# A change to a kernel

A Trainium2 kernel in Tile for eight cores. Each change is traced through the code before it is run; then its result is given, and at the end why.

## The inputs

From the reference program:

~~~python
kernel_name = 'mk_macaron_d2_jaxref_r8_b50540'
~~~

The reference program's inputs, by name, type and shape, before any split over the cores:

~~~text
L0_attn_x: bfloat16 [4, 1024, 128]
L0_attn_w_q: bfloat16 [128, 128]
L0_attn_w_k: bfloat16 [128, 32]
L0_attn_w_v: bfloat16 [128, 32]
L0_attn_w_o: bfloat16 [128, 128]
L0_ffn_W_r: bfloat16 [128, 128]
L0_ffn_W_k: bfloat16 [128, 128]
L0_ffn_W_v: bfloat16 [128, 128]
L0_ffn_mu_r: bfloat16 [128]
L0_ffn_mu_k: bfloat16 [128]
L1_attn_W_in: bfloat16 [128, 128]
L1_attn_b_in: bfloat16 [128]
L1_attn_log_A: bfloat16 [128]
L1_attn_B_vec: bfloat16 [128]
L1_attn_C: bfloat16 [128, 128]
L1_attn_D: bfloat16 [128]
L1_ffn_gate_w: bfloat16 [8, 128]
L1_ffn_expert_gate: bfloat16 [8, 352, 128]
L1_ffn_expert_up: bfloat16 [8, 352, 128]
L1_ffn_expert_down: bfloat16 [8, 128, 352]
L1_ffn_shared_gate: bfloat16 [352, 128]
L1_ffn_shared_up: bfloat16 [352, 128]
L1_ffn_shared_down: bfloat16 [128, 352]
~~~

## The kernel

This version passes the check below. Parts that the changes do not touch are left out, as marked.

~~~python
import ml_dtypes
import numpy as np
from concourse import bass, mybir
F32 = mybir.dt.float32
F16 = mybir.dt.float16
BF16 = mybir.dt.bfloat16
I32 = mybir.dt.int32
ALU = mybir.AluOpType
ACT = mybir.ActivationFunctionType
AX = mybir.AxisListType
ENG = mybir.EngineType
GROUPS = [list(range(8))]
CS = (128, 128, 96)
KONE = 64.0
# ... lines 15 to 34 left out
def _run(gen):
    for _ in gen:
        pass
def _mix(main, chain, lead=0, per=1):
    for _ in range(lead):
        next(chain, None)
    for _ in main:
        for _ in range(per):
            next(chain, None)
    _run(chain)
def kernel(tc, ins, outs):
    nc = tc.nc
    x_in = ins["L0_attn_x"]
# ... lines 48 to 56 left out
    pid = nc.sync.partition_id()
    par = pid % 2
    own0 = par * 512
    COMPUTE = {ENG.PE, ENG.Activation, ENG.DVE, ENG.Pool}
    def tiles2(ap, hb):
        return ap[:, hb * 256:(hb + 1) * 256].rearrange("d (p t) -> d t p", t=2)
    def half(ap, n=2):
        return ap.rearrange("d (p t) -> d t p", t=n)
    def HS(hb):
        return slice(2 * hb, 2 * hb + 2)
    def CO(hb):
        return slice(256 * hb, 256 * hb + 256)
    with tc.sbuf_pool(name="cst", bufs=1) as C, tc.sbuf_pool(name="wk", bufs=2) as W:
        xa = C.tile([128, 4, 128], BF16, name="xa")
        xh = C.tile([1, 128], BF16, name="xh")
        core = C.tile([128, 16], F32, name="core")
        rope = C.tile([128, 4, 16], F32, name="rope")
        eyeh = C.tile([128, 128], F16, name="eyeh")
        eyeb = C.tile([128, 128], BF16, name="eyeb")
        osel = C.tile([128, 36], F32, name="osel")
        sel = C.tile([8, 1024], F16, name="sel")
        mus = C.tile([2, 128], BF16, name="mus")
        rows = C.tile([12, 128], BF16, name="rows")
        nat = C.tile([128, 5, 128], BF16, name="nat")
        wq = C.tile([128, 352], BF16, name="wq")
        wo = C.tile([128, 128], BF16, name="wo")
        gn = C.tile([88, 2, 4, 128], BF16, name="gn")
        un = C.tile([88, 2, 4, 128], BF16, name="un")
        dn = C.tile([128, 2, 352], BF16, name="dn")
        def tokens(t0):
            return bass.ds(own0 + t0, 256)
# ... lines 88 to 96 stand in the diff
        nc.sync.dma_start(out=core[:], in_=core_d[bass.ds(pid * 128, 128), :])
        nc.sync.dma_start(out=wq[:, 0:128], in_=ins["L0_attn_w_q"][:, :])
        nc.sync.dma_start(out=wq[:, 128:160], in_=ins["L0_attn_w_k"][:, :])
        nc.sync.dma_start(out=wq[:, 320:352], in_=ins["L0_attn_w_v"][:, :])
        for hb in range(2):
            nc.sync.dma_start(out=rope[:, HS(hb), :], in_=rope_d[tokens(256 * hb), :].rearrange("(p t) d -> p t d", t=2))
        for dst, ex in ((gn, "L1_ffn_expert_gate"), (un, "L1_ffn_expert_up")):
            nc.sync.dma_start(out=dst[:, 1, :, :], in_=ins[ex][bass.ds(pid, 1), :, :].rearrange("e (c p) d -> p (e c) d", p=88))
        nc.sync.dma_start(out=dn[:, 1, :], in_=ins["L1_ffn_expert_down"][bass.ds(pid, 1), :, :].rearrange("e p h -> p (e h)"))
        for dst, sh in ((gn, "L1_ffn_shared_gate"), (un, "L1_ffn_shared_up")):
# ... lines 107 to 111 left out
        nc.sync.dma_start(out=nat[:, 3, :], in_=ins["L1_attn_W_in"][:, :])
        nc.sync.dma_start(out=nat[:, 4, :], in_=ins["L1_attn_C"][:, :])
        w_in, w_c = nat[:, 3, :], nat[:, 4, :]
        neg = C.tile([128, 8], F32, name="neg")
        q_exp = C.tile([128, 4, 512], F16, name="q_exp")
# ... lines 117 to 129 stand in the diff
        omu = C.tile([128, 2], F32, name="omu")
        fw = C.tile([128, 4, 128], F16, name="fw")
# ... lines 132 to 143 stand in the diff
            ve = W.tile([128, n], F32, name="ve", tag="ve%d" % n)
            rs = W.tile([128, n], F32, name="rs", tag="rs%d" % n, bufs=3)
            R = slice(0, rows_)
            for i in range(n):
                nc.vector.bn_stats(out=st[R, i, :], in_=x[:, i, :])
            for i in range(n):
                nc.vector.bn_aggr(out=mv[R, i, :], in_=st[R, i, :])
            nc.vector.tensor_scalar(out=ve[R, :], in0=mv[R, :, 1], scalar1=1e-5, scalar2=None, op0=ALU.add)
            nc.gpsimd.tensor_tensor(out=rs[R, :], in0=ve[R, :], in1=neg[R, 0:n], op=ALU.pow)
            return mv, rs
# ... lines 154 to 193 stand in the diff
            nc.vector.scalar_tensor_tensor(out=xo.rearrange("p t d -> p (t d)"), in0=a[:], scalar=0.25, in1=x.rearrange("p t d -> p (t d)"), op0=ALU.mult, op1=ALU.add)
            yield
# ... lines 196 to 202 stand in the diff
        kvo = C.tile([128, 4, 64], F16, name="kvo")
        wsh = C.tile([128, 1088], BF16, name="wsh")
        wsend = C.tile([128, 1088], BF16, name="wsend")
        wall = C.tile([128, 8, 1088], BF16, name="wall")
        negA = C.tile([128, 1], F32, name="negA")
        bB = C.tile([128, 1], F32, name="bB")
        diagD = C.tile([128, 128], F16, name="diagD")
        zer = C.tile([128, 512], F32, name="zer")
# ... lines 211 to 303 stand in the diff
                    pg = alloc([128, 352], BF16, "pg")
                    for c in range(4):
# ... lines 306 to 342 stand in the diff
                for g in range(4):
                    for j in range(4):
                        sm = P.tile([128, 2, 512], F32, name="sm", tag="sm", bufs=2)
                        for h in range(2):
                            nc.tensor.matmul(sm[:, h, :], lhsT=qT[32 * g:32 * g + 32, i, j * 128:(j + 1) * 128], rhs=kT[32 * g:32 * g + 32, 4 * h:4 * h + 4, :].rearrange("p t k -> p (t k)"), start=True, stop=True, tile_position=(32 * g, 0))
                        nc.vector.reduce_max(out=nm[:, j, g:g + 1], in_=sm[:].rearrange("p h k -> p (h k)"), axis=AX.X)
                nc.vector.tensor_scalar(out=q_exp[:, i, :].rearrange("p (j g c) -> p j g c", j=4, g=4)[:, :, :, 8:9], in0=nm[:].unsqueeze(3), scalar1=-1.0 / KONE, scalar2=None, op0=ALU.mult)
            for i in range(4):
                pqt = P.tile([128, 512], F16, name="pqx", tag="pqx", bufs=2)
                for j in range(4):
                    nc.tensor.transpose(pqt[:, j * 128:(j + 1) * 128], q_exp[:, i, j * 128:(j + 1) * 128], eyeh[:])
                nc.vector.tensor_copy(out=qT[:, i, :], in_=pqt[:])
        def rest(guarded, M):
            x2 = M.tile([128, 4, 128], F32, name="x2")
# ... lines 357 to 363 stand in the diff
            hse = M.tile([128, 2], F32, name="hse")
            hl = M.tile([128, 512], F32, name="hl")
            hf = M.tile([128, 512], F16, name="hf")
            x5T = M.tile([128, 512], F16, name="x5T")
            def post(i, po, alloc):
                ob = W.tile([128, 512], F32, name="ob", tag="ob")
                nc.vector.tensor_copy(out=ob[:], in_=po[:])
                yield
                pot = alloc([128, 4, 36], F32, "pot")
                for j in range(4):
                    nc.tensor.matmul(pot[:, j, :], lhsT=ob[:, j * 128:(j + 1) * 128], rhs=osel[:], start=True, stop=True)
                    if j < 3:
                        yield
                potv = pot[:].rearrange("p j (g c) -> p g j c", g=4)
                rc = W.tile([128, 4, 4, 1], F32, name="rc", tag="rc")
                nc.vector.reciprocal(out=rc[:], in_=potv[:, :, :, 8:9])
                on = W.tile([128, 4, 4, 8], F16, name="on", tag="on")
                nc.vector.tensor_tensor(out=on[:], in0=potv[:, :, :, 0:8], in1=rc[:].to_broadcast([128, 4, 4, 8]), op=ALU.mult)
                if not guarded:
                    sm = W.tile([128, 4, 4, 1], F32, name="smc", tag="smc")
                    nc.vector.tensor_copy(out=sm[:], in_=potv[:, :, :, 8:9])
                yield
                pon = alloc([128, 128], F16, "pon")
                nc.tensor.transpose(pon[:], on[:].rearrange("p g j e -> p (g j e)"), eyeh[:])
                onT = W.tile([128, 128], F16, name="onT", tag="onT")
                nc.vector.tensor_copy(out=onT[:], in_=pon[:])
                yield
                pax = alloc([128, 128], F32, "pax")
                nc.tensor.matmul(pax[:], lhsT=onT[:], rhs=wo[:], start=True, stop=True)
                nc.vector.tensor_tensor(out=x2[:, i, :], in0=pax[:], in1=x1[:, i, :], op=ALU.add)
                if not guarded:
                    o1 = W.tile([128, 16], F32, name="o1", tag="o1")
                    o2 = W.tile([128, 16], F32, name="o2", tag="o2")
                    smv = sm[:].rearrange("p g j c -> p (g j c)")
                    nc.gpsimd.tensor_scalar(out=o1[:], in0=smv, scalar1=1e-30, scalar2=None, op0=ALU.is_ge)
                    nc.gpsimd.tensor_scalar(out=o2[:], in0=smv, scalar1=1e30, scalar2=None, op0=ALU.is_le)
                    nc.gpsimd.tensor_tensor(out=o1[:], in0=o1[:], in1=o2[:], op=ALU.mult)
                    nc.vector.tensor_reduce(out=okc[:, i:i + 1], in_=o1[:], op=ALU.min, axis=AX.X)
                yield
# ... lines 403 to 414 stand in the diff
                        (recv,) = cc.sems
                        cc.remote_dma_broadcast_einops(hal[:], hs[:], remote_sem=recv, repeat="R p f -> S p R f")
                        cc.wait_inc(recv, 16, acquire=[hal[:]])
                    yield
# ... lines 419 to 429 stand in the diff
                for i in range(2):
                    nc.vector.tensor_scalar(out=xc[:, i, :], in0=x[:, 2 * hb + i, :], scalar1=mv[:, i, 0:1], scalar2=None, op0=ALU.subtract)
                yield
# ... lines 433 to 436 left out
                for i in range(2):
                    nc.vector.scalar_tensor_tensor(out=lot[:, i, :], in0=xc[:, i, :], scalar=rs[:, i:i + 1], in1=hit[:, i, :], op0=ALU.mult, op1=ALU.subtract)
                hi = W.tile([128, 256], F16, name="hi", tag="hi")
                lo = W.tile([128, 256], F16, name="lo", tag="lo")
                xs = W.tile([128, 8, 256], F16, name="xs", tag="xs")
                st["hi"], st["xs"] = hi, xs
# ... lines 443 to 456 stand in the diff
                m8 = W.tile([128, 2, 8], F32, name="m8", tag="m8")
                lg = W.tile([128, 2, 8], F32, name="lg", tag="lg")
                nc.vector.tensor_copy(out=lg[:], in_=pl[:])
# ... lines 460 to 480 left out
                nc.vector.tensor_tensor(out=cb[:], in0=em[:], in1=zs[:].unsqueeze(2).to_broadcast([128, 2, 8]), op=ALU.mult)
                yield
                pc = alloc([8, 256], F16, "pc")
# ... lines 484 to 490 stand in the diff
                    pb = alloc([128, 2, 256], F32, "pb")
                    for k in range(2):
# ... lines 493 to 502 stand in the diff
                H = HS(hb)
                hi, xs = st["hi"], st["xs"]
                groups = []
                for e in range(9):
                    groups.append([(e, 0), (e, 1)])
# ... lines 508 to 512 left out
                hhs = {}
                def up(gi):
                    gr = groups[gi]
                    n, w = CS[gr[0][1]], 256 * len(gr)
                    pg = PG.tile([128, 512], F32, name="pgate", tag="g", bufs=2)
                    pu = PG.tile([128, 512], F32, name="pup", tag="u", bufs=3)
# ... lines 519 to 526 left out
                    for k, (e, c) in enumerate(gr):
                        if 1 <= e <= 2:
                            v = hh[0:n, k * 256:(k + 1) * 256]
                            nc.gpsimd.tensor_tensor(out=v, in0=v, in1=st["wb0"][0:n, e - 1, :], op=ALU.mult)
                    hhs[gi] = hh
                def down(gi):
# ... lines 533 to 539 stand in the diff
                for gi in range(G + D):
                    if gi < G:
                        up(gi)
                    if gi >= D:
                        down(gi - D)
                    yield
# ... lines 546 to 556 stand in the diff
            def ssm_state():
                nc.vector.tensor_copy(out=hse[:, 0:1], in_=hl[:, 511:512])
                nc.vector.tensor_reduce(out=hse[:, 1:2], in_=okc[:], op=ALU.min, axis=AX.X)
                with tc.collective(replica_groups=GROUPS, shared_outs=[hst[:]], sems=1) as cc:
                    (recv,) = cc.sems
                    cc.remote_dma_broadcast_einops(hst[:], hse[:], remote_sem=recv, repeat="R p f -> S p R f")
                    cc.wait_inc(recv, 16, acquire=[hst[:]])
                hj2 = W.tile([128, 8], F32, name="hj2")
                hin = W.tile([128, 1], F32, name="hin")
                nc.vector.scalar_tensor_tensor(out=hj2[:], in0=hst[:, :, 0], scalar=1.0, in1=core[:, 8:16], op0=ALU.mult, op1=ALU.mult, accum_out=hin[:])
                return hin
            def ssm_out(hb, hin, alloc):
                nc.vector.scalar_tensor_tensor(out=hf[:, CO(hb)], in0=Apw[:, CO(hb)], scalar=hin[:], in1=hl[:, CO(hb)], op0=ALU.mult, op1=ALU.add)
# ... lines 570 to 580 stand in the diff
            with tc.psum_pool(name="pa", bufs=1, reuse_waits="tile") as PA:
                def ba(shape, dt, name):
                    return PA.tile(shape, dt, name=name, tag="bk", bufs=2)
                def S(n):
                    i, kt = steps[n]
                    for hp in range(2):
                        sc[n, hp] = PA.tile([128, 2, 512], F32, name="s2", tag="s2", bufs=3)
# ... lines 588 to 590 left out
                def E(n):
                    for hp in range(2):
                        pe[n, hp] = W.tile([128, 2, 512], BF16, name="pe", tag="pe", bufs=6)
                        nc.scalar.activation(pe[n, hp][:], sc[n, hp][:], ACT.Exp, scale=scale)
                def AV(n):
                    i, kt = steps[n]
                    if kt == 0:
# ... lines 598 to 614 stand in the diff
                def chain(i, alloc):
                    yield from post(i, po[i], alloc)
# ... lines 617 to 655 stand in the diff
                _run(ssm_in(1, bm))
                hin = ssm_state()
                _run(ssm_out(0, hin, bm))
                _run(ssm_out(1, hin, bm))
                pa_, pb_ = moe_prep(x5, 0, bm, st2A), moe_prep(x5, 1, bm, st2B)
# ... lines 661 to 682 left out
                def emit(hb):
                    with tc.collective(replica_groups=GROUPS, shared_outs=[every[hb][:]], sems=1) as cc:
                        (recv,) = cc.sems
                        cc.remote_dma_broadcast_einops(every[hb][:], ob6[hb][:].rearrange("p t d -> p (t d)"), remote_sem=recv, repeat="R p f -> S p R f")
                        cc.wait_inc(recv, 16, acquire=[every[hb][:]])
                    for r in range(2):
                        eng = nc.sync if (hb == 0 or r == 0) else nc.scalar
# ... lines 690 to 703 left out
~~~

## The check

Each version is built for the chip and then run in the instruction-level simulator with its race detector on. The run must end, and the outputs must be finite and agree with the reference within bounds. A version can fail by a data race, a semaphore race, a deadlock, NaN or inf, wrong values, a read of memory that it has not written, or a refusal by the build. The simulator fills memory that was never written with NaN and refuses most reads of bytes that still belong to an earlier tile. Tile gives a tile its slot at its first write; tiles of one tag take their slots in the order in which the code first writes them, while other ready work may be reordered; a deadlock over slots is found when the kernel is built. The race detector takes semaphore waits and drains, with what follows from them, as order. Queue order serves between TensorE's matmuls and transposes, except in the row-tile case below; on another engine it does not order a compute instruction's write after an earlier compute instruction's read, whatever the distance. It also counts as data races, when nothing orders them, two engines on one PSUM bank and 32-partition quadrant, reads included; two matmuls from different row tiles of one tiling mode into one bank and quadrant; and two Pool instructions in which different Q7 cores both read or both write the same 16 partitions, the cores being counted from each operand's start partition. A wait on an engine's compute instruction covers its earlier compute instructions. Most reads of SBUF or PSUM bytes last written under another tensor's name are refused, padding included.

## Change 1, to the kernel above

~~~diff
--- before.py
+++ after.py
@@ -88,9 +88,9 @@
         nc.scalar.dma_start(out=eyeh[:], in_=eyeh_d[:, :])
         nc.scalar.dma_start(out=nat[:, 1, :], in_=ins["L0_ffn_W_k"][:, :])
         nc.scalar.dma_start(out=nat[:, 0, :], in_=ins["L0_ffn_W_r"][:, :])
+        nc.gpsimd.dma_start(out=xh[:], in_=x_in[0, 511:512, :])
         nc.gpsimd.dma_start(out=mus[0:1, :], in_=ins["L0_ffn_mu_r"][:].unsqueeze(0))
         nc.gpsimd.dma_start(out=mus[1:2, :], in_=ins["L0_ffn_mu_k"][:].unsqueeze(0))
-        nc.gpsimd.dma_start(out=xh[:], in_=x_in[0, 511:512, :])
         for hb in range(2):
             nc.sync.dma_start(out=xa[:, HS(hb), :], in_=x_in[0, tokens(256 * hb), :].rearrange("(p t) d -> p t d", t=2))
         nc.scalar.dma_start(out=nat[:, 2, :], in_=ins["L0_ffn_W_v"][:, :])
@@ -117,13 +117,6 @@
         k_exp = C.tile([128, 8, 128], F16, name="k_exp")
         v_aug = C.tile([128, 8, 4, 32], F16, name="v_aug")
         warm = C.tile([128, 1], F32, name="warm")
-        nc.vector.memset(neg[:], -0.5)
-        nc.scalar.activation(warm[:], neg[:, 0:1], ACT.Exp)
-        for t_ in (q_exp, k_exp, v_aug):
-            nc.vector.memset(t_[:], 0.0)
-        nc.vector.memset(k_exp[:].rearrange("p t (g c) -> p t g c", g=4)[:, :, :, 8:9], KONE)
-        nc.vector.memset(v_aug[:, :, :, 8:9], 1.0)
-        nc.vector.tensor_copy(out=eyeb[:], in_=eyeh[:])
         vecs = C.tile([128, 4], F32, name="vecs")
         gateT = C.tile([128, 8], BF16, name="gateT")
         mu = C.tile([128, 2], F32, name="mu")
@@ -132,12 +125,6 @@
         wv = C.tile([128, 128], BF16, name="wv")
         wsrc = wq[:, 0:160].rearrange("p (h two f) -> p h two f", two=2, f=4)
         wdst = wq[:, 160:320].rearrange("p (h two f) -> p h two f", two=2, f=4)
-        def weave(dst, src, eng=None):
-            o, i = dst.rearrange("d (p t) -> d p t", t=2), src.rearrange("d (t p) -> d p t", t=2)
-            if eng is None:
-                nc.vector.tensor_copy(out=o, in_=i)
-            else:
-                eng.copy(out=o, in_=i)
         def ln_stats(x, n, rows_=128):
             st = W.tile([128, n, 6], F32, name="st", tag="st%d" % n)
             mv = W.tile([128, n, 2], F32, name="mv", tag="mv%d" % n, bufs=3)
@@ -154,40 +141,39 @@
         def ln_apply(dst, x, mv, rs, n):
             for i in range(n):
                 nc.vector.tensor_scalar(out=dst[:, i, :], in0=x[:, i, :], scalar1=mv[:, i, 0:1], scalar2=rs[:, i:i + 1], op0=ALU.subtract, op1=ALU.mult)
-        def ln_T(x, dstT, alloc, eng=None):
+        def ln_T(x, dstT, alloc, swap=False):
             mv, rs = ln_stats(x, 2)
             yield
             xn = W.tile([128, 2, 128], F16, name="xn", tag="xn")
             ln_apply(xn, x, mv, rs, 2)
             pt = alloc([128, 256], F16, "pt")
             for i in range(2):
-                nc.tensor.transpose(pt[:, i * 128:(i + 1) * 128], xn[:, i, :], eyeh[:])
+                k = 1 - i if swap else i
+                nc.tensor.transpose(pt[:, k * 128:(k + 1) * 128], xn[:, i, :], eyeh[:])
             yield
-            weave(dstT, pt[:], eng)
+            nc.vector.tensor_copy(out=dstT, in_=pt[:])
             yield
-        def ffn0(xT, hb, x, xo, alloc):
-            c0 = 256 * hb
-            pk = alloc([128, 2, 256], F32, "pk")
-            nc.tensor.matmul(pk[:, 0, :], lhsT=fw[:, 2, :], rhs=xT[:, c0 + 1:c0 + 257], start=True, stop=False)
-            nc.tensor.matmul(pk[:, 0, :], lhsT=fw[:, 3, :], rhs=xT[:, c0:c0 + 256], start=False, stop=True)
+        def ffn0(xT, x, xo, alloc):
+            pk = alloc([128, 256], F32, "pk")
+            nc.tensor.matmul(pk[:], lhsT=fw[:, 2, :], rhs=xT[:, 1:257], start=True, stop=False)
+            nc.tensor.matmul(pk[:, 0:128], lhsT=fw[:, 3, :], rhs=xT[:, 129:257], start=False, stop=False)
+            nc.tensor.matmul(pk[:, 128:256], lhsT=fw[:, 3, :], rhs=xT[:, 0:128], start=False, stop=True)
+            ka = W.tile([128, 256], F16, name="ka", tag="ka")
             rk = W.tile([128, 256], F32, name="rk", tag="rk")
-            nc.scalar.activation(rk[:], pk[:, 0, :], ACT.Relu)
+            nc.vector.tensor_scalar(out=rk[:], in0=pk[:], scalar1=0.0, scalar2=None, op0=ALU.max)
+            nc.vector.tensor_tensor(out=ka[:], in0=rk[:], in1=rk[:], op=ALU.mult)
             yield
             pr_ = alloc([128, 256], F32, "pr")
-            cur, prv = tiles2(xT[:, 1:513], hb), tiles2(xT[:, 0:512], hb)
-            for i in range(2):
+            for i, (cur, prv) in enumerate(((129, 0), (1, 129))):
                 o = pr_[:, i * 128:(i + 1) * 128]
-                nc.tensor.matmul(o, lhsT=cur[:, i, :], rhs=fw[:, 0, :], start=True, stop=False)
-                nc.tensor.matmul(o, lhsT=prv[:, i, :], rhs=fw[:, 1, :], start=False, stop=True)
+                nc.tensor.matmul(o, lhsT=xT[:, cur:cur + 128], rhs=fw[:, 0, :], start=True, stop=False)
+                nc.tensor.matmul(o, lhsT=xT[:, prv:prv + 128], rhs=fw[:, 1, :], start=False, stop=True)
             th = W.tile([128, 256], F32, name="th", tag="th")
             nc.scalar.activation(th[:], pr_[:], ACT.Tanh, scale=0.5)
-            ka = W.tile([128, 256], F16, name="ka", tag="ka")
-            nc.vector.tensor_tensor(out=ka[:], in0=pk[:, 0, :], in1=rk[:], op=ALU.mult)
             yield
             pkv = alloc([128, 256], F32, "pkv")
-            kav = half(ka[:])
             for i in range(2):
-                nc.tensor.matmul(pkv[:, i * 128:(i + 1) * 128], lhsT=kav[:, i, :], rhs=wv[:], start=True, stop=True)
+                nc.tensor.matmul(pkv[:, i * 128:(i + 1) * 128], lhsT=ka[:, (1 - i) * 128:(2 - i) * 128], rhs=wv[:], start=True, stop=True)
             yield
             a = W.tile([128, 256], F32, name="fa", tag="fa")
             nc.vector.scalar_tensor_tensor(out=a[:], in0=th[:], scalar=1.0, in1=pkv[:], op0=ALU.add, op1=ALU.mult)
@@ -196,7 +182,7 @@
         x1 = C.tile([128, 4, 128], F32, name="x1")
         kT = C.tile([128, 8, 128], F16, name="kT")
         qT = C.tile([128, 4, 512], F16, name="qT")
-        xT = C.tile([128, 513], F16, name="xT")
+        xT = C.tile([128, 2, 258], F16, name="xT")
         xT2 = C.tile([128, 512], F16, name="xT2")
         kvs = C.tile([128, 4, 64], F16, name="kvs")
         kva = C.tile([128, 8, 256], F16, name="kva")
@@ -211,93 +197,52 @@
         Apw = C.tile([128, 512], F32, name="Apw")
         okc = C.tile([128, 4], F32, name="okc")
         flag = C.tile([1, 1], I32, name="flag")
-        with tc.psum_pool(name="pp", bufs=1) as P0, tc.manual_schedule(engines=COMPUTE):
-            def b0(shape, dt, name):
-                return P0.tile(shape, dt, name=name, tag="b0", bufs=8)
-            lnA = ln_T(xa[:, HS(0), :], xT[:, 1:257], b0)
-            lnB = ln_T(xa[:, HS(1), :], xT[:, 257:513], b0)
-            next(lnA)
-            pm = b0([128, 2], BF16, "pm")
-            nc.tensor.transpose(pm[:], mus[:], eyeb[0:2, 0:2])
-            pw = b0([128, 3, 128], BF16, "pw")
-            for i in (1, 0, 2):
-                nc.tensor.transpose(pw[:, i, :], nat[:, i, :], eyeb[:])
-            nc.vector.tensor_copy(out=mu[:], in_=pm[:])
-            nc.vector.tensor_scalar(out=omu[:], in0=mu[:], scalar1=-1.0, scalar2=1.0, op0=ALU.mult, op1=ALU.add)
-            for i in (1, 0):
-                nc.scalar.activation(fw[:, 2 * i, :], pw[:, i, :], ACT.Copy, scale=mu[:, i:i + 1])
-                nc.scalar.activation(fw[:, 2 * i + 1, :], pw[:, i, :], ACT.Copy, scale=omu[:, i:i + 1])
-            nc.scalar.copy(out=wv[:], in_=pw[:, 2, :])
-            mvh, rsh = ln_stats(xh[:].unsqueeze(1), 1, rows_=1)
-            next(lnB)
-            next(lnA)
-            rsm = W.tile([1, 1], F32, name="rsm")
-            nc.vector.tensor_tensor(out=rsm[:], in0=rsh[0:1, 0:1], in1=core[0:1, 0:1], op=ALU.mult)
-            xnh = W.tile([1, 128], F16, name="xnh")
-            nc.vector.tensor_scalar(out=xnh[:], in0=xh[:], scalar1=mvh[0:1, 0, 0:1], scalar2=rsm[:], op0=ALU.subtract, op1=ALU.mult)
-            pth = b0([128, 2], F16, "pth")
-            nc.tensor.transpose(pth[:, 0:1], xnh[:], eyeh[0:1, 0:1])
-            next(lnA)
-            nc.vector.tensor_copy(out=xT[:, 0:1], in_=pth[:, 0:1])
-            next(lnB)
-            nc.gpsimd.tensor_copy(out=wdst[:, :, 0, :], in_=wsrc[:, :, 1, :])
-            nc.gpsimd.tensor_copy(out=wdst[:, :, 1, :], in_=wsrc[:, :, 0, :])
-            for i, n in enumerate(["L1_attn_b_in", "L1_attn_log_A", "L1_attn_B_vec", "L1_attn_D"]):
-                nc.gpsimd.dma_start(out=rows[i:i + 1, :], in_=ins[n][:].unsqueeze(0))
-            nc.gpsimd.dma_start(out=rows[4:12, :], in_=ins["L1_ffn_gate_w"][:, :])
-            def front(hb):
-                H = HS(hb)
-                yield from ffn0(xT, hb, xa[:, H, :], x1[:, H, :], b0)
-                yield from ln_T(x1[:, H, :], xT2[:, CO(hb)], b0)
-                lv = tiles2(xT2, hb)
-                pq = {}
-                for i in range(2):
-                    pq[i] = b0([128, 352], F32, "pq")
-                    nc.tensor.matmul(pq[i][:], lhsT=lv[:, i, :], rhs=wq[:], start=True, stop=True)
-                yield
-                for i in range(2):
-                    t = 2 * hb + i
-                    p = pq[i]
-                    A = W.tile([128, 160], F32, name="rA", tag="rA")
-                    B = W.tile([128, 160], F32, name="rB", tag="rB")
-                    cosb = rope[:, t, 0:8].unsqueeze(1).to_broadcast([128, 20, 8])
-                    sinb = rope[:, t, 8:16].unsqueeze(1).to_broadcast([128, 20, 8])
-                    nc.vector.tensor_tensor(out=A[:].rearrange("p (h e) -> p h e", e=8), in0=p[:, 0:160].rearrange("p (h e) -> p h e", e=8), in1=cosb, op=ALU.mult)
-                    nc.vector.tensor_tensor(out=B[:].rearrange("p (h e) -> p h e", e=8), in0=p[:, 160:320].rearrange("p (h e) -> p h e", e=8), in1=sinb, op=ALU.mult)
-                    nc.scalar.copy(out=kvs[:, t, 32:64], in_=p[:, 320:352])
-                    nc.vector.tensor_tensor(out=kvs[:, t, 0:32], in0=A[:, 128:160], in1=B[:, 128:160], op=ALU.add)
-                    nc.gpsimd.tensor_copy(out=k_exp[:, t, :].rearrange("p (g c) -> p g c", g=4)[:, :, 0:8], in_=kvs[:, t, 0:32].rearrange("p (g e) -> p g e", g=4))
-                    qd = q_exp[:, t, :].rearrange("p (j g c) -> p g j c", j=4, g=4)[:, :, :, 0:8]
-                    nc.vector.tensor_tensor(out=qd, in0=A[:, 0:128].rearrange("p (g j e) -> p g j e", g=4, j=4), in1=B[:, 0:128].rearrange("p (g j e) -> p g j e", g=4, j=4), op=ALU.add)
-                    if i == 0:
-                        yield
-                pkt = b0([128, 256], F16, "pkt")
-                for i in range(2):
-                    nc.tensor.transpose(pkt[:, i * 128:(i + 1) * 128], k_exp[:, 2 * hb + i, :], eyeh[:])
-                nc.scalar.copy(out=kT[:, H, :], in_=pkt[:].rearrange("p (t k) -> p t k", t=2))
-                nc.gpsimd.tensor_copy(out=v_aug[:, H, :, 0:8], in_=kvs[:, H, 32:64].rearrange("p t (g e) -> p t g e", g=4))
-                yield
-                for i in range(2):
-                    pqt = b0([128, 512], F16, "pqt")
-                    for j in range(4):
-                        nc.tensor.transpose(pqt[:, j * 128:(j + 1) * 128], q_exp[:, 2 * hb + i, j * 128:(j + 1) * 128], eyeh[:])
-                    if i == 0:
-                        nc.vector.tensor_copy(out=qT[:, 2 * hb + i, :], in_=pqt[:])
-                    else:
-                        nc.scalar.copy(out=qT[:, 2 * hb + i, :], in_=pqt[:])
-                    yield
-            fA, fB = front(0), front(1)
-            next(fA)
-            next(fA)
-            next(lnB)
-            for _ in range(20):
-                next(fA, None)
-                next(fB, None)
-            with tc.collective(replica_groups=GROUPS, shared_outs=[kva[:]], sems=1) as cc:
-                (recv,) = cc.sems
-                cc.remote_dma_broadcast_einops(kva[:], kvs[:].rearrange("p t f -> p (t f)"), remote_sem=recv, repeat="R p f -> S p R f")
-                cc.wait_inc(recv, 16, acquire=[kva[:]])
-            nc.sync.dma_start(out=kvo[:].rearrange("p t f -> p (t f)"), in_=kva[:, bass.ds((pid // 2) * 2 + (1 - par), 1), :].rearrange("p r f -> p (r f)"))
+        def front(hb, alloc):
+            H = HS(hb)
+            yield from ffn0(xT[:, hb, 0:257], xa[:, H, :], x1[:, H, :], alloc)
+            yield from ln_T(x1[:, H, :], xT2[:, CO(hb)], alloc)
+            pq = {}
+            for i in range(2):
+                pq[i] = alloc([128, 352], F32, "pq")
+                nc.tensor.matmul(pq[i][:], lhsT=xT2[:, (2 * hb + i) * 128:(2 * hb + i + 1) * 128], rhs=wq[:], start=True, stop=True)
+                if hb:
+                    yield from qkv_tile(hb, i, pq[i])
+            if hb == 0:
+                yield
+                for i in range(2):
+                    yield from qkv_tile(hb, i, pq[i])
+        def qkv_tile(hb, i, p):
+            t = 2 * hb + i
+            A = W.tile([128, 160], F32, name="rA", tag="rA")
+            B = W.tile([128, 160], F32, name="rB", tag="rB")
+            cosb = rope[:, t, 0:8].unsqueeze(1).to_broadcast([128, 20, 8])
+            sinb = rope[:, t, 8:16].unsqueeze(1).to_broadcast([128, 20, 8])
+            nc.vector.tensor_tensor(out=A[:].rearrange("p (h e) -> p h e", e=8), in0=p[:, 0:160].rearrange("p (h e) -> p h e", e=8), in1=cosb, op=ALU.mult)
+            nc.vector.tensor_tensor(out=B[:].rearrange("p (h e) -> p h e", e=8), in0=p[:, 160:320].rearrange("p (h e) -> p h e", e=8), in1=sinb, op=ALU.mult)
+            if hb == 0:
+                nc.scalar.copy(out=kvs[:, t, 32:64], in_=p[:, 320:352])
+            else:
+                nc.vector.tensor_copy(out=kvs[:, t, 32:64], in_=p[:, 320:352])
+            nc.vector.tensor_tensor(out=kvs[:, t, 0:32], in0=A[:, 128:160], in1=B[:, 128:160], op=ALU.add)
+            nc.gpsimd.tensor_copy(out=k_exp[:, t, :].rearrange("p (g c) -> p g c", g=4)[:, :, 0:8], in_=kvs[:, t, 0:32].rearrange("p (g e) -> p g e", g=4))
+            nc.gpsimd.tensor_copy(out=v_aug[:, t, :, 0:8], in_=kvs[:, t, 32:64].rearrange("p (g e) -> p g e", g=4))
+            qd = q_exp[:, t, :].rearrange("p (j g c) -> p g j c", j=4, g=4)[:, :, :, 0:8]
+            nc.vector.tensor_tensor(out=qd, in0=A[:, 0:128].rearrange("p (g j e) -> p g j e", g=4, j=4), in1=B[:, 0:128].rearrange("p (g j e) -> p g j e", g=4, j=4), op=ALU.add)
+            yield
+        def keys(ts, alloc, eng):
+            pkt = alloc([128, 512], F16, "pkt")
+            for n, t in enumerate(ts):
+                nc.tensor.transpose(pkt[:, n * 128:(n + 1) * 128], k_exp[:, t, :], eyeh[:])
+            o, i_ = kT[:, ts[0]:ts[-1] + 1, :].rearrange("p t k -> p (t k)"), pkt[:, 0:128 * len(ts)]
+            if eng is nc.scalar:
+                eng.copy(out=o, in_=i_)
+            else:
+                eng.tensor_copy(out=o, in_=i_)
+        def queries(t, alloc):
+            pqt = alloc([128, 512], F16, "pqt")
+            for j in range(4):
+                nc.tensor.transpose(pqt[:, j * 128:(j + 1) * 128], q_exp[:, t, j * 128:(j + 1) * 128], eyeh[:])
+            nc.vector.tensor_copy(out=qT[:, t, :], in_=pqt[:])
         def w_own(alloc):
             for e, dst in ((1, wsend), (0, wsh)):
                 for k, src in ((0, gn), (1, un)):
@@ -306,37 +251,105 @@
                         nc.tensor.transpose(pg[:, c * 88:(c + 1) * 88], src[:, e, c, :], eyeb[0:88, 0:88])
                         if c == 1:
                             yield
-                    nc.vector.tensor_copy(out=dst[:, 352 * k:352 * k + 352], in_=pg[:])
+                    nc.scalar.copy(out=dst[:, 352 * k:352 * k + 352], in_=pg[:])
                     yield
                 pd = alloc([128, 3, 128], BF16, "pd")
                 for c in range(3):
                     nc.tensor.transpose(pd[0:CS[c], c, :], dn[:, e, c * 128:c * 128 + CS[c]], eyeb[:])
-                nc.vector.memset(dst[96:128, 960:1088], 0.0)
-                nc.vector.tensor_copy(out=dst[:, 704:960], in_=pd[:, 0:2, :].rearrange("p a b -> p (a b)"))
-                nc.vector.tensor_copy(out=dst[0:96, 960:1088], in_=pd[0:96, 2, :])
-                yield
-                if e == 1:
-                    with tc.collective(replica_groups=GROUPS, shared_outs=[wall[:]], sems=1) as cc:
-                        (recv,) = cc.sems
-                        cc.remote_dma_broadcast_einops(wall[:], wsend[:], remote_sem=recv, repeat="R p f -> S p R f")
-                        cc.wait_inc(recv, 16, acquire=[wall[:]])
-                    yield
+                nc.gpsimd.memset(dst[96:128, 960:1088], 0.0)
+                nc.scalar.copy(out=dst[:, 704:960], in_=pd[:, 0:2, :].rearrange("p a b -> p (a b)"))
+                nc.scalar.copy(out=dst[0:96, 960:1088], in_=pd[0:96, 2, :])
+                yield
+        MAN = tc.manual_schedule(engines=COMPUTE)
+        MAN.__enter__()
+        P0 = tc.psum_pool(name="pp", bufs=1)
+        P0v = P0.__enter__()
+        def b0(shape, dt, name):
+            return P0v.tile(shape, dt, name=name, tag="b0", bufs=8)
+        nc.vector.memset(neg[:], -0.5)
+        nc.scalar.activation(warm[:], neg[:, 0:1], ACT.Exp)
+        nc.vector.memset(k_exp[:], 0.0)
+        nc.vector.memset(k_exp[:].rearrange("p t (g c) -> p t g c", g=4)[:, :, :, 8:9], KONE)
+        nc.vector.memset(q_exp[:, 0:2, :], 0.0)
+        nc.vector.memset(v_aug[:], 0.0)
+        nc.vector.memset(v_aug[:, :, :, 8:9], 1.0)
+        nc.vector.tensor_copy(out=eyeb[:], in_=eyeh[:])
+        mvh, rsh = ln_stats(xh[:].unsqueeze(1), 1, rows_=1)
+        lnA = ln_T(xa[:, HS(0), :], xT[:, 0, 1:257], b0, swap=True)
+        lnB = ln_T(xa[:, HS(1), :], xT[:, 1, 1:257], b0, swap=True)
+        curf = [b0]
+        def af(shape, dt, name):
+            return curf[0](shape, dt, name)
+        fA, fB = front(0, af), front(1, af)
+        next(lnA)
+        pm = b0([128, 2], BF16, "pm")
+        nc.tensor.transpose(pm[:], mus[:], eyeb[0:2, 0:2])
+        pw = b0([128, 3, 128], BF16, "pw")
+        for i in (1, 0, 2):
+            nc.tensor.transpose(pw[:, i, :], nat[:, i, :], eyeb[:])
+        rsm = W.tile([1, 1], F32, name="rsm")
+        nc.vector.tensor_tensor(out=rsm[:], in0=rsh[0:1, 0:1], in1=core[0:1, 0:1], op=ALU.mult)
+        xnh = W.tile([1, 128], F16, name="xnh")
+        nc.vector.tensor_scalar(out=xnh[:], in0=xh[:], scalar1=mvh[0:1, 0, 0:1], scalar2=rsm[:], op0=ALU.subtract, op1=ALU.mult)
+        nc.vector.tensor_copy(out=mu[:], in_=pm[:])
+        nc.vector.tensor_scalar(out=omu[:], in0=mu[:], scalar1=-1.0, scalar2=1.0, op0=ALU.mult, op1=ALU.add)
+        for i in (1, 0):
+            nc.scalar.activation(fw[:, 2 * i, :], pw[:, i, :], ACT.Copy, scale=mu[:, i:i + 1])
+            nc.scalar.activation(fw[:, 2 * i + 1, :], pw[:, i, :], ACT.Copy, scale=omu[:, i:i + 1])
+        nc.scalar.copy(out=wv[:], in_=pw[:, 2, :])
+        pth = b0([128, 2], F16, "pth")
+        nc.tensor.transpose(pth[:, 0:1], xnh[:], eyeh[0:1, 0:1])
+        wo_ = w_own(b0)
+        def step(*gens):
+            for g_ in gens:
+                next(g_, None)
+        step(lnB, lnA)
+        nc.vector.tensor_copy(out=xT[:, 0, 0:1], in_=pth[:, 0:1])
+        step(lnA, lnB, fA, lnB)
+        nc.vector.tensor_copy(out=xT[:, 1, 0:1], in_=xT[:, 0, 128:129])
+        step(fA, fA, fA, fA)
+        nc.gpsimd.tensor_copy(out=wdst[:, :, 0, :], in_=wsrc[:, :, 1, :])
+        nc.gpsimd.tensor_copy(out=wdst[:, :, 1, :], in_=wsrc[:, :, 0, :])
+        step(fB, wo_, wo_, wo_, fA, fB, fB, fA, fA, fB, wo_, wo_, fA)
+        keys([0], b0, nc.scalar)
+        pqt0 = b0([128, 512], F16, "pqt")
+        for j in range(4):
+            nc.tensor.transpose(pqt0[:, j * 128:(j + 1) * 128], q_exp[:, 0, j * 128:(j + 1) * 128], eyeh[:])
+        step(fB)
+        nc.vector.tensor_copy(out=qT[:, 0, :], in_=pqt0[:])
+        step(fA)
+        keys([1], b0, nc.scalar)
+        nc.vector.memset(q_exp[:, 2:4, :], 0.0)
+        step(wo_, wo_, wo_, wo_, wo_, wo_, wo_)
+        for i, n in enumerate(["L1_attn_b_in", "L1_attn_log_A", "L1_attn_B_vec", "L1_attn_D"]):
+            nc.gpsimd.dma_start(out=rows[i:i + 1, :], in_=ins[n][:].unsqueeze(0))
+        nc.gpsimd.dma_start(out=rows[4:12, :], in_=ins["L1_ffn_gate_w"][:, :])
+        P0.__exit__(None, None, None)
+        def exchange():
+            with tc.collective(replica_groups=GROUPS, shared_outs=[kva[:]], sems=1) as cc:
+                (recv,) = cc.sems
+                cc.remote_dma_broadcast_einops(kva[:], kvs[:].rearrange("p t f -> p (t f)"), remote_sem=recv, repeat="R p f -> S p R f")
+                cc.wait_inc(recv, 16, acquire=[kva[:]])
+            nc.sync.dma_start(out=kvo[:].rearrange("p t f -> p (t f)"), in_=kva[:, bass.ds((pid // 2) * 2 + (1 - par), 1), :].rearrange("p r f -> p (r f)"))
+        def w_all():
+            with tc.collective(replica_groups=GROUPS, shared_outs=[wall[:]], sems=1) as cc:
+                (recv,) = cc.sems
+                cc.remote_dma_broadcast_einops(wall[:], wsend[:], remote_sem=recv, repeat="R p f -> S p R f")
+                cc.wait_inc(recv, 16, acquire=[wall[:]])
+        def vectors(alloc):
             pv = alloc([128, 12], BF16, "pv")
             nc.tensor.transpose(pv[:], rows[:], eyeb[0:12, 0:12])
             nc.vector.tensor_copy(out=vecs[:], in_=pv[:, 0:4])
             nc.vector.tensor_copy(out=gateT[:], in_=pv[:, 4:12])
-            yield
             nc.scalar.activation(negA[:], vecs[:, 1:2], ACT.Exp)
             nc.vector.tensor_scalar(out=negA[:], in0=negA[:], scalar1=-1.0, scalar2=None, op0=ALU.mult)
             nc.vector.tensor_tensor(out=bB[:], in0=vecs[:, 0:1], in1=vecs[:, 2:3], op=ALU.mult)
             nc.vector.tensor_scalar(out=diagD[:], in0=eyeh[:], scalar1=vecs[:, 3:4], scalar2=None, op0=ALU.mult)
             nc.vector.memset(zer[:], 0.0)
             nc.vector.tensor_tensor_scan(out=Apw[:], data0=negA[:].to_broadcast([128, 512]), data1=zer[:], initial=1.0, op0=ALU.mult, op1=ALU.add)
-            yield
         def wexp(e):
             return wsh if e == 0 else wall[:, e - 1, :]
         scale = float(1.0 / np.sqrt(np.float32(8.0)))
-        ORDER = (0, 3, 1, 2)
         def true_max(P):
             for i in range(4):
                 nm = W.tile([128, 4, 4], F32, name="nm", tag="nm")
@@ -357,7 +370,7 @@
             x3 = M.tile([128, 4, 128], F32, name="x3")
             x4 = M.tile([128, 4, 128], F32, name="x4")
             x5 = M.tile([128, 4, 128], F32, name="x5")
-            xT3 = M.tile([128, 514], F16, name="xT3")
+            xT3 = M.tile([128, 2, 258], F16, name="xT3")
             hal = M.tile([128, 8, 2], F16, name="hal")
             hs = M.tile([128, 2], F16, name="hs")
             hst = M.tile([128, 8, 2], F32, name="hst")
@@ -403,12 +416,14 @@
             def ln3(i, alloc):
                 mv, rs = ln_stats(x2[:, i:i + 1, :], 1)
                 yield
+                yield
                 xn = W.tile([128, 1, 128], F16, name="xn3", tag="xn3")
                 ln_apply(xn, x2[:, i:i + 1, :], mv, rs, 1)
                 pt = alloc([128, 128], F16, "pt3")
                 nc.tensor.transpose(pt[:], xn[:, 0, :], eyeh[:])
                 yield
-                nc.vector.tensor_copy(out=tiles2(xT3[:, 1:513], i // 2)[:, i % 2, :], in_=pt[:])
+                c0 = 1 if i % 2 else 129
+                nc.vector.tensor_copy(out=xT3[:, i // 2, c0:c0 + 128], in_=pt[:])
                 if i == 3:
                     nc.vector.tensor_copy(out=hs[:], in_=pt[:, 126:128])
                     with tc.collective(replica_groups=GROUPS, shared_outs=[hal[:]], sems=1) as cc:
@@ -419,11 +434,13 @@
                     hj = W.tile([128, 8], F32, name="hj")
                     hv = W.tile([128, 1], F32, name="hv")
                     nc.vector.scalar_tensor_tensor(out=hj[:], in0=hal[:, :, 1], scalar=1.0, in1=core[:, 8:16], op0=ALU.mult, op1=ALU.mult, accum_out=hv[:])
-                    nc.vector.tensor_copy(out=xT3[:, 0:1], in_=hv[:])
+                    nc.vector.tensor_copy(out=xT3[:, 0, 0:1], in_=hv[:])
                 yield
             def ffn_again(hb, alloc):
-                yield from ffn0(xT3[:, 0:513], hb, x2[:, HS(hb), :], x3[:, HS(hb), :], alloc)
-            def moe_prep(x, hb, alloc, st):
+                if hb:
+                    nc.vector.tensor_copy(out=xT3[:, 1, 0:1], in_=xT3[:, 0, 128:129])
+                yield from ffn0(xT3[:, hb, 0:257], x2[:, HS(hb), :], x3[:, HS(hb), :], alloc)
+            def moe_prep(x, hb, alloc, st, dve=False):
                 H = HS(hb)
                 mv, rs = ln_stats(x[:, H, :], 2)
                 xc = W.tile([128, 2, 128], F32, name="xc", tag="xc")
@@ -443,14 +460,14 @@
                 pt = alloc([128, 2, 256], F16, "ptm")
                 for i in range(2):
                     nc.tensor.transpose(pt[:, 0, i * 128:(i + 1) * 128], hit[:, i, :], eyeh[:])
-                weave(hi[:], pt[:, 0, :], nc.scalar)
+                nc.vector.tensor_copy(out=hi[:], in_=pt[:, 0, :])
                 yield
                 for i in range(2):
                     nc.tensor.transpose(pt[:, 1, i * 128:(i + 1) * 128], lot[:, i, :], eyeh[:])
-                weave(lo[:], pt[:, 1, :], nc.scalar)
+                nc.vector.tensor_copy(out=lo[:], in_=pt[:, 1, :])
                 yield
                 pl = alloc([128, 2, 8], F32, "pl")
-                hv_, lv_ = half(hi[:]), half(lo[:])
+                hv_, lv_ = hi[:].rearrange("d (t p) -> d t p", t=2), lo[:].rearrange("d (t p) -> d t p", t=2)
                 for i in range(2):
                     nc.tensor.matmul(pl[:, i, :], lhsT=hv_[:, i, :], rhs=gateT[:], start=True, stop=False)
                     nc.tensor.matmul(pl[:, i, :], lhsT=lv_[:, i, :], rhs=gateT[:], start=False, stop=True)
@@ -484,7 +501,7 @@
                 for i in range(2):
                     nc.tensor.transpose(pc[:, i * 128:(i + 1) * 128], cb[:, i, :], eyeh[:])
                 cT = W.tile([8, 256], F16, name="cT", tag="cT")
-                weave(cT[:], pc[:], nc.scalar)
+                nc.vector.tensor_copy(out=cT[:], in_=pc[:])
                 yield
                 st["wb"] = []
                 for e2 in range(4):
@@ -493,10 +510,13 @@
                         e = 2 * e2 + k
                         nc.tensor.matmul(pb[:, k, :], lhsT=sel[:, e * 128:(e + 1) * 128], rhs=cT[:], start=True, stop=True)
                     wb = W.tile([128, 2, 256], F16, name="wb", tag="wb0" if e2 == 0 else "wb", bufs=2)
-                    nc.scalar.copy(out=wb[:], in_=pb[:])
                     if e2 == 0:
+                        (nc.vector.tensor_copy if dve else nc.scalar.copy)(out=wb[:], in_=pb[:])
                         st["wb0"] = wb
+                    elif dve:
+                        nc.vector.tensor_tensor(out=xs[:, 2 * e2:2 * e2 + 2, :], in0=pb[:], in1=hi[:].unsqueeze(1).to_broadcast([128, 2, 256]), op=ALU.mult)
                     else:
+                        nc.scalar.copy(out=wb[:], in_=pb[:])
                         nc.gpsimd.tensor_tensor(out=xs[:, 2 * e2:2 * e2 + 2, :], in0=wb[:], in1=hi[:].unsqueeze(1).to_broadcast([128, 2, 256]), op=ALU.mult)
                     yield
             def moe_main(x, xo, hb, st, PG):
@@ -533,7 +553,7 @@
                     gr = groups[gi]
                     n = CS[gr[0][1]]
                     for k, (e, c) in enumerate(gr):
-                        hv = half(hhs[gi][0:n, k * 256:(k + 1) * 256])
+                        hv = hhs[gi][0:n, k * 256:(k + 1) * 256].rearrange("h (t p) -> h t p", t=2)
                         for t in range(2):
                             nc.tensor.matmul(pout[:, t, :], lhsT=hv[:, t, :], rhs=wexp(e)[0:n, 704 + c * 128:832 + c * 128], start=(gi == 0 and k == 0 and t == 0), stop=(gi == G - 1 and k == len(gr) - 1), skip_group_check=True)
                 D = 2
@@ -546,11 +566,11 @@
                 nc.vector.scalar_tensor_tensor(out=xo, in0=pout[:], scalar=0.5, in1=x[:, H, :], op0=ALU.mult, op1=ALU.add)
                 yield
             def ssm_in(hb, alloc):
-                yield from ln_T(x4[:, HS(hb), :], x5T[:, CO(hb)], alloc, nc.scalar)
+                yield from ln_T(x4[:, HS(hb), :], x5T[:, CO(hb)], alloc)
                 pu = alloc([128, 256], F32, "pssm")
                 nc.tensor.matmul(pu[:], lhsT=w_in, rhs=x5T[:, CO(hb)], start=True, stop=True)
                 bt = W.tile([128, 256], F32, name="bt", tag="bt")
-                nc.scalar.activation(bt[:], pu[:], ACT.Identity, scale=vecs[:, 2:3], bias=bB[:])
+                nc.scalar.activation(bt[:].rearrange("d (p t) -> d t p", t=2), pu[:].rearrange("d (t p) -> d t p", t=2), ACT.Identity, scale=vecs[:, 2:3], bias=bB[:])
                 yield
                 nc.vector.tensor_tensor_scan(out=hl[:, CO(hb)], data0=negA[:].to_broadcast([128, 256]), data1=bt[:], initial=(0.0 if hb == 0 else hl[:, 255:256]), op0=ALU.mult, op1=ALU.add)
                 yield
@@ -570,11 +590,13 @@
                 yield
                 py = alloc([128, 2, 128], F32, "py")
                 for i in range(2):
-                    nc.tensor.matmul(py[:, i, :], lhsT=tiles2(x5T, hb)[:, i, :], rhs=diagD[:], start=True, stop=False)
+                    nc.tensor.matmul(py[:, i, :], lhsT=x5T[:, (2 * hb + i) * 128:(2 * hb + i + 1) * 128], rhs=diagD[:], start=True, stop=False)
                     nc.tensor.matmul(py[:, i, :], lhsT=tiles2(hf, hb)[:, i, :], rhs=w_c, start=False, stop=True)
                 nc.vector.tensor_tensor(out=x5[:, HS(hb), :], in0=py[:], in1=x4[:, HS(hb), :], op=ALU.add)
                 yield
-            steps = [(i, kt) for i in ORDER for kt in range(8)]
+            steps = [(0, kt) for kt in range(4)] + [(3, kt) for kt in range(4)]
+            steps += [(i, kt) for i in (0, 3) for kt in range(4, 8)]
+            steps += [(i, kt) for i in (1, 2) for kt in range(8)]
             N = len(steps)
             sc, pe, po = {}, {}, {}
             stA, stB, st2A, st2B = {}, {}, {}, {}
@@ -598,58 +620,90 @@
                         po[i] = ba([128, 512], F32, "po")
                     for g in range(4):
                         nc.tensor.matmul(po[i][32 * g:32 * g + 32, :], lhsT=v_aug[:, kt, g, :], rhs=pe[n, g // 2][:, g % 2, :], start=(kt == 0), stop=(kt == 7))
-                def chain0():
-                    for _ in range(5):
-                        yield
+                def bs(shape, dt, name):
+                    return PA.tile(shape, dt, name=name, tag="s2", bufs=3)
+                def early():
+                    curf[0] = ba
+                    yield from fB
+                    keys([2, 3], ba, nc.vector)
+                    exchange()
+                    yield
+                    queries(3, ba)
+                    yield
+                    queries(2, ba)
+                    yield
+                    queries(1, ba)
+                    yield
+                    yield
+                    yield from other()
+                    w_all()
+                    yield
+                def other():
                     nc.gpsimd.tensor_copy(out=k_exp[:, 4:8, :].rearrange("p t (g c) -> p t g c", g=4)[:, :, :, 0:8], in_=kvo[:, :, 0:32].rearrange("p t (g e) -> p t g e", g=4))
                     nc.gpsimd.tensor_copy(out=v_aug[:, 4:8, :, 0:8], in_=kvo[:, :, 32:64].rearrange("p t (g e) -> p t g e", g=4))
-                    pko = ba([128, 512], F16, "pko")
-                    for i in range(4):
-                        nc.tensor.transpose(pko[:, i * 128:(i + 1) * 128], k_exp[:, 4 + i, :], eyeh[:])
-                    nc.vector.tensor_copy(out=kT[:, 4:8, :], in_=pko[:].rearrange("p (t k) -> p t k", t=4))
-                    yield
-                    yield from w_own(ba)
+                    keys([4, 5, 6, 7], bs, nc.vector)
+                    yield
                 cur = [ba]
                 def al(shape, dt, name):
                     return cur[0](shape, dt, name)
                 def chain(i, alloc):
                     yield from post(i, po[i], alloc)
                     yield from ln3(i, alloc)
+                    if i == 0 and not guarded:
+                        vectors(alloc)
+                        yield
                     if i == 1:
                         yield from ffn_again(0, alloc)
-                        yield from moe_prep(x3, 0, alloc, stA)
-                fill = chain0() if not guarded else iter(())
-                with tc.manual_schedule(engines=COMPUTE):
+                        yield from moe_prep(x3, 0, alloc, stA, True)
+                    if i == 2:
+                        yield from ffn_again(1, alloc)
+                        yield from moe_prep(x3, 1, alloc, stB)
+                fills = [] if guarded else [early()]
+                def slot():
+                    while fills:
+                        try:
+                            next(fills[0])
+                            return
+                        except StopIteration:
+                            fills.pop(0)
+                def attend():
                     S(0)
                     for n in range(N):
                         E(n)
                         if n + 1 < N:
                             S(n + 1)
-                        next(fill, None)
+                        if n == 0:
+                            for _ in range(6):
+                                slot()
+                        slot()
                         AV(n)
-                        next(fill, None)
-                        if n >= N - 8:
-                            next(fill, None)
-                        if steps[n][1] == 7 and n + 1 < N:
-                            _run(fill)
-                            fill = chain(steps[n][0], al)
-                obl = post(ORDER[-1], po[ORDER[-1]], al)
+                        slot()
+                        if 12 <= n < 24:
+                            slot()
+                        i, kt = steps[n]
+                        if kt == 7:
+                            ch = chain(i, al)
+                            next(ch)
+                            if n + 1 < N:
+                                fills.append(ch)
+                            else:
+                                return ch
+                if guarded:
+                    with tc.manual_schedule(engines=COMPUTE):
+                        ch2 = attend()
+                else:
+                    ch2 = attend()
+                    MAN.__exit__(None, None, None)
+                nc.scalar.activation(warm[:], pe[N - 1, 1][:, 0, 0:1], ACT.Silu)
                 cur[0] = None
-                next(obl)
-                nc.scalar.activation(warm[:], neg[:, 0:1], ACT.Silu)
             with tc.psum_pool(name="pq_", bufs=1, reuse_waits="tile") as PG:
                 def bm(shape, dt, name):
                     return PG.tile(shape, dt, name=name, tag="m", bufs=2)
                 cur[0] = bm
-                def chain_b():
-                    yield from obl
-                    yield from ln3(2, bm)
-                    yield from ffn_again(1, bm)
-                    yield from moe_prep(x3, 1, bm, stB)
-                cb_ = chain_b()
-                for _ in fill:
-                    next(cb_, None)
-                _run(cb_)
+                while fills:
+                    slot()
+                    next(ch2, None)
+                _run(ch2)
                 _run(moe_main(x3, x4[:, HS(0), :], 0, stA, PG))
                 _run(ssm_in(0, bm))
                 _run(moe_main(x3, x4[:, HS(1), :], 1, stB, PG))
~~~

### Trace

1. Hunks in order.
- The `xh` load moves ahead of the two `mus` loads on Pool.
- The memsets of `neg`, `q_exp`, `k_exp` and `v_aug` move to after `MAN.__enter__()`, and `weave` goes.
- `ln_T` gains `swap`. `ffn0` reads halves of the new `xT[128,2,258]`.
- `front`, `keys` and `queries` become functions with an `alloc`, and `qkv_tile` one that is handed its tile `p`.
- `w_own` evacuates on ScalarE, and its memset of `dst[96:128, 960:1088]` moves from `nc.vector` to `nc.gpsimd`.
- P0 (tag `b0`, 8 banks) is entered and left by hand. `exchange`, `w_all` and `vectors` are split out.
- `xT3` takes the `xT` shape, `ln3` gains a yield, and `moe_prep` gains `dve`.
- `steps` is reordered. `early`, `slot` and `attend` drive the pool PA.

2. Does the swapped layout keep the token shift? With `(p t)`, t=2, tile 0 holds even tokens and tile 1 odd ones. With `k = 1 - i`, odd tokens go to columns 1..128 of `xT[:, hb]`, even ones to 129..256, and the halo to 0.
- `pk[:, 0:128]` (odd) adds `xT[:, 129:257]`, the even token of the same pair.
- `pk[:, 128:256]` (even) adds `xT[:, 0:128]`, which is the halo and odd tokens 0..126.
- `((129, 0), (1, 129))` agrees for `pr`, and `ka[:, (1 - i) * 128:...]` turns the order back.
- `xT[:, 1, 0:1] = xT[:, 0, 128:129]` is odd p=127, token 255. `hs` takes column 127 of tile 3, token 511.

The indices hold.

3. Do the readers after `weave` agree? `xT2`, `hi`, `cT`, `xs` and `hh` are all tile-major now, and `down` slices with `"h (t p) -> h t p"`. In `ssm_in` the activation writes `bt` as `(p t)` from `pu` as `(t p)`, so the scan runs in token order. `py` takes contiguous blocks of `x5T` and `tiles2(hf, hb)`. Values agree. The `dve` multiply has one PSUM input, `pb`, and one SBUF input, which is legal.

4. Is the accumulation in `pk` sound? The first matmul starts over all 256 columns, and the next two add to disjoint halves. In the Trainium skill's page on PSUM, a matmul without the first flag adds where the bit is set, and the first matmul set every column. The arithmetic closes.

5. P0 slots, eight of tag `b0`. First writes: pm 1, pw 2, pth 3, ptA 4, ptB 5, pk 6, pr 7, pkv 8; then fB pk 9 in slot 1, pg 10, pg 11, pt 12, pr 13, pkv 14, pq 15 and 16, pd 17, pkt 18, pqt0 19. Each reuse comes after the old tile's last read in code: tile 9 after `mu` reads pm, tile 16 after fA's `a` reads pkv, tile 19 after wo4 copies pg. fA has had nine steps before `keys([0])`, the ninth being `qkv_tile(0, 0)`. fB has had five at `P0.__exit__`, stopping after its statistics with no PSUM tile open. No cycle here.

6. Attention start. At n=0 six slots run fB's four remaining steps, then `keys([2, 3])` with `exchange()`, then `queries(3)`. The next slot gives `queries(2)`; after AV(0), which opens po[0], comes `queries(1)`. S(2) at n=1 finds kT 2; S(4) at n=3 finds qT 3. `other` uses tag `s2`, so it needs no `bk` slot; po[0] and po[3] hold both from n=4 to n=11, and `early` is over at n=2. Chains begin at n=11 with the copy of po[0], and from n=12 have one free `bk` slot and one open tile at a time. No deadlock appears.

7. The moved memset. `nc.gpsimd.memset(dst[96:128, 960:1088], 0.0)` is the only printed Pool compute operand that starts off partition 0. Which Pool instructions are its neighbours? In the sequence, the two `nc.gpsimd.tensor_copy(out=wdst...)` come first. Then fB1, wo1 to wo3, fA6, fB2, fB3, fA7, fA8 and fB4 issue nothing on Pool (`ffn0` has no Pool line, and `ln_T`'s pow for fA was in step 5). wo5 then issues the memset, and fA9 follows with the `k_exp` and `v_aug` copies.

8. Does the pairing match the check's rule? The `wdst` copies start at partition 0, so core 6 writes partitions 96..111 and core 7 writes 112..127. The memset starts at 96; counted from its start, core 0 writes 96..111 and core 1 writes 112..127. Different cores write the same 16 partitions, though the bytes differ (`wq` against `wsend`). The rule names partitions, not bytes, and counts read pairs too.

9. Is there an order between them? The memset is the first write to `wsend[96:128, 960:1088]` and has no input, so no data dependence makes it wait on the `wdst` copies. The Trainium skill's page on the GPSIMD engine says consecutive Pool instructions are no barrier between Q7 cores. On the other side, the `k_exp` copy waits for VectorE's write of `kvs`, which follows the `wdst` copies through `wq` and the matmul but not the memset. The pair `k_exp` and memset is unordered as well. The e=0 memset repeats this near `v_aug`. Nothing printed supplies a wait; before the change the memset ran on VectorE, where the rule does not apply.

10. The end of PA. Chain 1 gets its first step at n=23 and two slots at each of n=24..31, so it stops at its 17th yield. Its yields: `post` 1..7, `ln3` 8..11, `ffn0` 12..15, `moe_prep` 16 after `xc`. If the left-out lines 433 to 436 hold no yield, the 17th is after the copy of `hi`, with `pt` of tag `bk` still to be written by the `lot` transposes after PA has closed. Those lines are not printed, so this stays a second risk.

11. Weighing. The layout, slots and attention order hold. The Pool pair of steps 7 to 9 rests on printed lines and exists on every schedule, since the Pool order is fixed by the manual schedule. The split `pt` of step 10 depends on unseen lines. The forecast is a data race between Pool instructions, with some doubt over whether the detector demands common bytes.

Verdict before the run: it fails with a data race (chance of passing: 30 in 100).

### Result

The version passed the check.

## Why change 1 passed

A near version deadlocked:

~~~text
concourse.bass_interp.DeadlockException: Deadlock detected!
Tile pv_778 (needed by I-779, InstMatmult from kernel.py::341) is waiting for a slot of tag 'bk' of pool 'pa' (bufs=2); all of that tag's slots are held by po_771, pot_769.
If the tiles on a line above must be live at the same time, raise bufs= for their tag or give some of them another tag.
Core 0, ins I-780, InstTensorCopy from kernel.py::342 deadlocked waiting for instruction I-779, InstMatmult from kernel.py::341 to complete in instruction I-780
Core 0, ins I-781, InstTensorCopy from kernel.py::343 deadlocked waiting for instruction I-779, InstMatmult from kernel.py::341 to complete in instruction I-781
[cut]
~~~

From that version to this one:

~~~diff
--- before.py
+++ after.py
@@ -650,4 +650,7 @@
                     yield from post(i, po[i], alloc)
                     yield from ln3(i, alloc)
+                    if i == 0 and not guarded:
+                        vectors(alloc)
+                        yield
                     if i == 1:
                         yield from ffn_again(0, alloc)
@@ -670,11 +673,12 @@
                         if n + 1 < N:
                             S(n + 1)
+                        if n == 0:
+                            for _ in range(6):
+                                slot()
                         slot()
                         AV(n)
                         slot()
-                        if n < 5 or 12 <= n < 24:
+                        if 12 <= n < 24:
                             slot()
-                        if n == 16 and not guarded:
-                            vectors(ba)
                         i, kt = steps[n]
                         if kt == 7:
~~~

The place most easily broken is tag `bk` of pool `pa` (bufs=2), which `vectors` enters with `pv`. The rule comes from the message and the stated check: a third tile waits until an earlier one's last access, and here, where the compute engines run under `tc.manual_schedule`, a last access that can only follow an instruction queued behind the waiting one closes a cycle: `pot`'s j=3 matmul and the later matmuls into `po[1]` come after `pv`'s transpose on TensorE.

In the near version `vectors(ba)` ran at n == 16. Chain 3 got its first step at n=15, so the three slots at n=16 issue the `pot` matmuls j=0, 1 and 2, while AV(16) opens `po[1]`. `pot` still owes j=3 and its readers, and `po[1]` gathers until n=23. The message names `pv_778` waiting, `po_771` and `pot_769` holding; that these are `po[1]` and chain 3's `pot` follows from the printed order, since `po[0]` and `po[3]` are copied out and chain 0 is over by then, and the order of ids fits. I-780 and I-781 are likely the `vecs` and `gateT` copies.

Now `vectors(alloc)` follows `yield from ln3(i, alloc)` in chain 0. Chain 0 takes its first step at n=11, and the eleventh of the twelve slots at n=12 to 15 runs `vectors`. By then `po[0]` is copied to `ob`, `pt3` is copied out and only `po[3]` is held, so `pv` has the other slot.

The six slots at n == 0 also put `keys([2, 3], ba, nc.vector)` before S(2). In the near version S(2) preceded it; that read was not run.

The trace in hindsight. Step 9 went wrong: "Nothing printed supplies a wait". This kernel prints no wait for its compute instructions; the builder generates them, so a missing printed wait shows nothing. The counts in steps 7 and 8 stand, and the hazard of two cores on the same 16 partitions is real on trn2, but no unordered pair was shown. The run reported none on `nc.gpsimd.memset(dst[96:128, 960:1088], 0.0)`; whether a generated wait explains that, the printed code does not say. Step 11 called the pair present on every schedule without that evidence.

Step 6 closed the slots without visiting `vectors(alloc)`, the tile the near run failed on. Counting chain 0's eleven yields before it against twelve slots would have shown `po[3]` as the only other holder.

Step 10 named a second risk, `pt` split across the end of PA. Its count of 17 steps is right on the printed yields, but the passing run shows no such fault.

To carry over. When a helper that takes a PSUM tile moves between interleaved generators, list the holders of its tag at that exact step, counting a half-issued tile as held. In a kernel whose waits are generated, a missing printed wait does not prove a race.
